# A change to a kernel

A Trainium2 kernel in Tile for eight cores. Each change is traced through the code before it is run; then its result is given, and at the end why.

## The inputs

From the reference program:

~~~python
kernel_name = 'mk_xattn_ffn_d1_seqx_r4_061976'
~~~

The reference program's inputs, by name, type and shape, before any split over the cores:

~~~text
x: bfloat16 [8, 256, 512]
ctx_2048: bfloat16 [8, 256, 512]
L0_xattn_Wq: bfloat16 [512, 512]
L0_xattn_Wk: bfloat16 [128, 512]
L0_xattn_Wv: bfloat16 [128, 512]
L0_xattn_Wfc: bfloat16 [512, 512]
L0_xattn_bfc: bfloat16 [512]
L0_ffn_gate_weight: bfloat16 [8, 512]
L0_ffn_gate_w: bfloat16 [8, 352, 512]
L0_ffn_up_w: bfloat16 [8, 352, 512]
L0_ffn_down_w: bfloat16 [8, 512, 352]
L0_ffn_sh_gate_w: bfloat16 [704, 512]
L0_ffn_sh_up_w: bfloat16 [704, 512]
L0_ffn_sh_down_w: bfloat16 [512, 704]
~~~

## The kernel

This version passes the check below.

~~~python
from contextlib import ExitStack
import concourse.bass as bass
import concourse.tile as tile
from concourse import mybir
from concourse.libnrt import PhysicalAddress, get_dma_mask_from_physical, logical_to_physical_core_id
from concourse.masks import make_identity
from concourse.kernels.custom_comms.operand import DstId, remote_transfer
BF = mybir.dt.bfloat16
F32 = mybir.dt.float32
ALU = mybir.AluOpType
ACT = mybir.ActivationFunctionType
AX = mybir.AxisListType
ENG = mybir.EngineType
GROUPS = [list(range(8))]
ALL = ("core_a", "core_b", "hbm")
P = 128
FC = [(0, 128), (128, 128), (256, 96)]
OVER = 1e34
VMAX = 1e3
SHIFT = 180.0
NK = 32
LIMIT = 64
PIECES = [(0, 1, 4, 0, 2), (1, 4, 8, 0, 1), (2, 4, 8, 1, 2)]
def input_shard_spec():
    return {
        "x": (ALL, None, None),
        "ctx_2048": (ALL, None, None),
        "L0_ffn_gate_w": (ALL, None, None),
        "L0_ffn_up_w": (ALL, None, None),
        "L0_ffn_down_w": (ALL, None, None),
        "L0_ffn_sh_gate_w": ("hbm", ("core_a", "core_b")),
        "L0_ffn_sh_up_w": ("hbm", ("core_a", "core_b")),
        "L0_ffn_sh_down_w": (("core_a", "core_b"), "hbm"),
    }
def _mask(arm, r):
    first = arm.logical - arm.logical % 8
    src, dst = (logical_to_physical_core_id(first + i, arm.node_id_4, trn_type="TRN2") for i in (r, 0))
    return src, dst, get_dma_mask_from_physical(src, dst)
def kernel(tc: tile.TileContext, ins: dict, outs: list) -> None:
    nc = tc.nc
    out = outs[0]
    x, ctx = ins["x"], ins["ctx_2048"]
    V, S, G, T = nc.vector, nc.scalar, nc.gpsimd, nc.tensor
    ORDERED = {ENG.PE, ENG.DVE, ENG.Activation}
    with ExitStack() as es:
        big = es.enter_context(tc.sbuf_pool(name="big", bufs=1))
        work = es.enter_context(tc.sbuf_pool(name="work", bufs=2))
        sEp = es.enter_context(tc.sbuf_pool(name="sE", bufs=8))
        stage = es.enter_context(tc.sbuf_pool(name="stage", bufs=1))
        st0_cm = tc.sbuf_pool(name="st0", bufs=1)
        st0 = st0_cm.__enter__()
        xs = big.tile([P, 2, 512], BF, name="xs")
        cs = st0.tile([P, 2, 512], BF, name="cs")
        wk = st0.tile([P, 512], BF, name="wk")
        wq = st0.tile([P, 4, 512], BF, name="wq")
        rx = big.tile([P, 8192], BF, name="rx")
        every = rx[:].rearrange("p (r t d) -> p r t d", r=8, t=2)
        wfc = rx[:, 0:2048].rearrange("p (a d) -> p a d", a=4)
        gw = rx[:, 2048:3584].rearrange("p (a d) -> p a d", a=3)
        uw = rx[:, 3584:5120].rearrange("p (a d) -> p a d", a=3)
        dw = rx[:, 5120:6528].rearrange("p (a d) -> p a d", a=4)
        sgu = stage.tile([P, 2, 3, 128], BF, name="sgu")
        sd = rx[:, 6528:6880]
        wv = rx[:, 6880:7392]
        bfcB = rx[:, 7392:7904]
        bfc = stage.tile([1, 512], BF, name="bfc")
        rw = stage.tile([8, 512], BF, name="rw")
        wqr = ins["L0_xattn_Wq"].rearrange("(a p) d -> p a d", p=P)
        nc.sync.dma_start(out=xs[:], in_=x[0].rearrange("(t p) d -> p t d", p=P))
        nc.scalar.dma_start(out=wk[:], in_=ins["L0_xattn_Wk"][:, :])
        nc.scalar.dma_start(out=cs[:], in_=ctx[0].rearrange("(t p) d -> p t d", p=P))
        nc.sync.dma_start(out=wq[:, 0:2], in_=wqr[:, 0:2])
        nc.sync.dma_start(out=wq[:, 2:4], in_=wqr[:, 2:4])
        nc.sync.dma_start(out=wv, in_=ins["L0_xattn_Wv"][:, :])
        for w, nm in enumerate(("L0_ffn_sh_gate_w", "L0_ffn_sh_up_w")):
            nc.sync.dma_start(out=sgu[:, w, 0:2, :], in_=ins[nm][0:256, :].rearrange("(a p) d -> p a d", p=P))
            nc.sync.dma_start(out=sgu[:96, w, 2, :], in_=ins[nm][256:352, :])
        nc.sync.dma_start(out=sd, in_=ins["L0_ffn_sh_down_w"][:, :])
        for wt_, nm in ((gw, "L0_ffn_gate_w"), (uw, "L0_ffn_up_w")):
            nc.sync.dma_start(out=wt_[:, 0:2, :], in_=ins[nm][0, 0:256].rearrange("(a p) d -> p a d", p=P))
        nc.sync.dma_start(out=dw, in_=ins["L0_ffn_down_w"][0].rearrange("(a p) f -> p a f", p=P))
        for wt_, nm in ((gw, "L0_ffn_gate_w"), (uw, "L0_ffn_up_w")):
            nc.sync.dma_start(out=wt_[:96, 2, :], in_=ins[nm][0, 256:352])
        nc.sync.dma_start(out=wfc, in_=ins["L0_xattn_Wfc"].rearrange("(a p) d -> p a d", p=P))
        nc.sync.dma_start(out=rw[:], in_=ins["L0_ffn_gate_weight"][:, :])
        nc.sync.dma_start(out=bfc[:], in_=ins["L0_xattn_bfc"][:].unsqueeze(0))
        nc.sync.dma_start(out=bfcB, in_=ins["L0_xattn_bfc"][:].partition_broadcast(P))
        dummy = st0.tile([P, 512], BF, name="dummy")
        identt = big.tile([P, P], BF, name="ident")
        ident = identt[:]
        Kp = big.tile([P, 8, 256], BF, name="Kp")
        KB = big.tile([P, 8, 4, NK], BF, name="KB")
        Qaug = big.tile([P, 2, 32, 32], BF, name="Qaug")
        selK = st0.tile([P, 8, 4, 32], BF, name="selK")
        shA = stage.tile([P, 1088], BF, name="shA")
        exA = [stage.tile([P, 8 * fn + 512], BF, name=f"exA{j}") for j, (f0, fn) in enumerate(FC)]
        V1 = big.tile([P, 2, 8, 17], BF, name="V1")
        nhalf = big.tile([P, 1], F32, name="nhalf")
        biasK = big.tile([P, 1], F32, name="biasK")
        V.memset(dummy[:], 0.0)
        G.memset(shA[:, 960:1088].bitcast(F32), 0.0)
        make_identity(nc, ident)
        G.memset(nhalf[:], -0.5)
        G.memset(selK[:].rearrange("p a b c -> p (a b c)").bitcast(F32), 0.0)
        G.memset(Qaug[:].rearrange("p a b c -> p (a b c)").bitcast(F32), 0.0)
        G.memset(Qaug[:, :, :, 17], SHIFT)
        ln, stats_done = {}, [False, False]
        def ln_stats(src, t, name):
            st = work.tile([P, 6], F32, name=name + "st")
            mv = work.tile([P, 2], F32, name=name + "mv")
            ve = work.tile([P, 1], F32, name=name + "ve")
            rs = work.tile([P, 1], F32, name=name + "rs")
            ln[name, t] = (mv, rs)
            V.bn_stats(out=st[:], in_=src)
            yield
            V.bn_aggr(out=mv[:], in_=st[:])
            yield
            V.tensor_scalar_add(ve[:], mv[:, 1:2], 1e-5)
            G.tensor_tensor(out=rs[:], in0=ve[:], in1=nhalf[:], op=ALU.pow)
        def evac(o, i, eng, scale=None):
            if eng == "v":
                if scale is None:
                    V.tensor_copy(o, i)
                else:
                    V.tensor_scalar_mul(o, i, scale)
            elif eng == "g":
                G.tensor_copy(o, i)
            elif scale is None:
                S.copy(o, i)
            else:
                S.mul(o, i, scale)
        xn = st0.tile([P, 2, 512], BF, name="xn")
        xnT = st0.tile([P, 4, 256], BF, name="xnT")
        cT = stage.tile([P, 4, 256], BF, name="cT")
        wkT = st0.tile([P, 4, P], BF, name="wkT")
        wvT = stage.tile([P, 4, P], BF, name="wvT")
        wqT = st0.tile([P, 4, 512], BF, name="wqT")
        kT = st0.tile([P, 256], BF, name="kT")
        wfcT = big.tile([P, 4, 512], BF, name="wfcT")
        rwT = big.tile([P, 4, 8], BF, name="rwT")
        a_sh = big.tile([P, 8, 1088], BF, name="a_sh")
        a_ex = [big.tile([P, 8, 8 * fn + 512], BF, name=f"a_ex{j}") for j, (f0, fn) in enumerate(FC)]
        QM0 = big.tile([P, 2, 8, 128], BF, name="QM0")
        cc_cm = tc.collective(replica_groups=GROUPS, sems=4,
                              shared_outs=[a_sh[:], a_ex[0][:], a_ex[1][:], a_ex[2][:]])
        cc = cc_cm.__enter__()
        sems = cc.sems
        arrivals = []
        def arrive():
            sem, inc, dst = arrivals.pop(0)
            cc.wait_inc(sem, inc, acquire=[dst])
        def bcast(i, dst, src):
            inc = cc.remote_dma_broadcast_einops(dst, src, remote_sem=sems[i], repeat="R p f -> S p R f")
            arrivals.append((sems[i], inc, dst))
        def tr4(pool, src, dst, n_in=P, n_out=P, eng="v", scale=None, name="ptr"):
            pt = pool.tile([P, 4, 128], BF, name=name)
            for k in range(4):
                T.transpose(pt[:n_out, k, 0:n_in], src(k), identt[:n_in, 0:n_in])
            yield
            evac(dst, pt[:n_out, :, 0:n_in], eng, scale)
        def run(g):
            for _ in g:
                pass
        def rows(w, *idx):
            return lambda k: w[idx + (slice(k * 128, (k + 1) * 128),)]
        def qtr(pool, t, c0, n, dst, name="pf", eng="v"):
            pt = pool.tile([P, 4, 128], BF, name=name)
            for c in range(n):
                T.transpose(pt[:, c, :], Qaug[:, t, 4 * (c0 + c):4 * (c0 + c) + 4, :].rearrange("p h s -> p (h s)"), ident)
            yield
            evac(dst, pt[:, 0:n, :], eng)
        SC = {"v": "v", "a": "a", "g": "v"}
        def f_sgu(pool, g):
            pt = pool.tile([P, 2, 352], BF, name="ptr")
            for w in range(2):
                for j, (f0, fn) in enumerate(FC):
                    T.transpose(pt[:, w, f0:f0 + fn], sgu[:fn, w, j, :], identt[:fn, 0:fn])
            yield
            evac(shA[:, 0:704].rearrange("p (w f) -> p w f", w=2), pt[:], g)
        def f_sd(pool, g):
            pt = pool.tile([P, 3, 128], BF, name="ptr")
            for j, (f0, fn) in enumerate(FC):
                T.transpose(pt[:fn, j, :], sd[:, f0:f0 + fn], ident)
            yield
            evac(shA[:, 704:960].rearrange("p (a d) -> p a d", a=2), pt[:, 0:2, :], "a", 0.5)
            evac(shA[:96, 960:1088], pt[:96, 2, :], "a", 0.5)
            bcast(0, a_sh[:], shA[:])
        with tc.psum_pool(name="ps0", bufs=3) as ps0, tc.psum_pool(name="psj", bufs=4) as psj, \
                tc.psum_pool(name="psd", bufs=1) as psd, tc.manual_schedule(engines=ORDERED):
            pd = psd.tile([P, 512], F32, name="pd")
            for _ in range(7):
                T.matmul(pd[:], dummy[:, 0:128], dummy[:], start=True, stop=True)
            V.memset(KB[:], 0.0)
            g0, g1 = ln_stats(xs[:, 0, :], 0, "ln1"), ln_stats(xs[:, 1, :], 1, "ln1")
            next(g0), next(g1)
            tk = tr4(ps0, rows(wk, slice(None)), wkT[:])
            next(tk)
            next(g0), next(g1)
            run(g0)
            V.tensor_copy(selK[:, :, :, 0:16], ident.rearrange("p (c d) -> p c d", c=8).unsqueeze(2).to_broadcast([P, 8, 4, 16]))
            run(tk)
            run(g1)
            tc0 = tr4(ps0, rows(cs, slice(None), 0), cT[:, :, 0:128], eng="a")
            tc1 = tr4(ps0, rows(cs, slice(None), 1), cT[:, :, 128:256])
            next(tc0), next(tc1)
            run(tc0), run(tc1)
            V.tensor_reduce(out=biasK[:], in_=ident.rearrange("p (r s) -> p r s", s=32)[:, :, 16:18],
                            op=ALU.add, axis=AX.XY, negate=True)
            V.tensor_scalar(xn[:, 0, :], xs[:, 0, :], ln["ln1", 0][0][:, 0:1], ln["ln1", 0][1][:], ALU.subtract, ALU.mult)
            tq = [tr4(ps0, rows(wq, slice(None), a), wqT[:, :, a * 128:(a + 1) * 128], eng="aava"[a]) for a in range(4)]
            next(tq[0])
            kps = psj.tile([P, 512], F32, name="pj")
            for k in range(4):
                T.matmul(kps[:, 0:256], wkT[:, k, :], cT[:, k, :], start=(k == 0), stop=(k == 3))
            run(tq[0])
            V.tensor_copy(kT[:], kps[:, 0:256])
            next(tq[1])
            V.tensor_scalar(xn[:, 1, :], xs[:, 1, :], ln["ln1", 1][0][:, 0:1], ln["ln1", 1][1][:], ALU.subtract, ALU.mult)
            run(tq[1])
            tx = [tr4(ps0, rows(xn, slice(None), t), xnT[:, :, t * 128:(t + 1) * 128], eng="v") for t in range(2)]
            next(tx[0])
            run(tx[0])
            def kproj(i):
                kp2 = psj.tile([P, 2, 256], F32, name="pj")
                for j in range(2):
                    T.matmul(kp2[:, j, :], selK[:, 2 * i + j, :, :].rearrange("p r s -> p (r s)"), kT[:], start=True, stop=True)
                if i % 2:
                    V.tensor_scalar_add(Kp[:, 2 * i:2 * i + 2, :], kp2[:], biasK[:])
                else:
                    S.activation(Kp[:, 2 * i:2 * i + 2, :], kp2[:], ACT.Identity, bias=biasK[:])
            kproj(0)
            next(tq[2])
            kproj(1)
            next(tq[3])
            run(tq[3])
            run(tq[2])
            next(tx[1])
            run(tx[1])
            sh = f_sgu(ps0, "a")
            next(sh)
            kproj(2)
            kproj(3)
            run(sh)
            for r in range(4):
                sl = slice(32 * r, 32 * r + 17)
                V.tensor_copy(KB[sl, :, r, :], Kp[sl, :, 0:NK])
            def qproj(t, eng):
                qps = psj.tile([P, 512], F32, name="pj")
                for k in range(4):
                    T.matmul(qps[:], xnT[:, k, t * 128:(t + 1) * 128], wqT[:, k, :], start=(k == 0), stop=(k == 3))
                evac(Qaug[:, t, :, 0:16], qps[:].rearrange("p (h d) -> p h d", d=16), eng)
            qproj(0, "a")
            run(f_sd(ps0, "a"))
            run(qtr(ps0, 0, 0, 4, QM0[:, 0, 0:4, :], name="ptr"))
            qproj(1, "a")
            run(qtr(ps0, 0, 4, 4, QM0[:, 0, 4:8, :], name="ptr"))
        G.memset(V1[:], 1.0)
        G.memset(exA[2][:, 768:1280].bitcast(F32), 0.0)
        st0_cm.__exit__(None, None, None)
        mid = es.enter_context(tc.sbuf_pool(name="mid", bufs=1))
        sA = es.enter_context(tc.sbuf_pool(name="sA", bufs=2))
        onesm = mid.tile([P, P], BF, name="onesm")
        ltri = mid.tile([P, P], BF, name="ltri")
        iotai = mid.tile([P, P], mybir.dt.int32, name="iotai")
        iota1 = mid.tile([P, P], BF, name="iota1")
        iota8 = mid.tile([P, 8], F32, name="iota8")
        gsb = mid.tile([P, 2, 8], F32, name="gsb")
        att = mid.tile([P, 2, 512], BF, name="att")
        attT = mid.tile([P, 4, 256], BF, name="attT")
        xsT = mid.tile([P, 4, 256], BF, name="xsT")
        xb = mid.tile([P, 2, 512], F32, name="xb")
        x1 = mid.tile([P, 2, 512], F32, name="x1")
        h = mid.tile([P, 2, 512], BF, name="h")
        hT = mid.tile([P, 4, 256], BF, name="hT")
        oh = mid.tile([P, 2, 8, 64], BF, name="oh")
        ohw = mid.tile([P, 2, 8, 64], BF, name="ohw")
        ohT = mid.tile([P, 2, 4, P], BF, name="ohT")
        hs = [mid.tile([P, 4, 512], BF, name=f"hs{t}") for t in range(2)]
        wg = mid.tile([P, 2, 4, 8], BF, name="wg")
        wg32 = mid.tile([P, 4, 8], F32, name="wg32")
        bfcT = mid.tile([P, 4], BF, name="bfcT")
        L0 = mid.tile([P, 2, 8], F32, name="L0")
        nsg = mid.tile([P, 8], F32, name="nsg")
        wt = mid.tile([P, 2, 8], BF, name="wt")
        Mb = mid.tile([P, 2, 8], BF, name="Mb")
        cnt = mid.tile([P, 2, 9], mybir.dt.int32, name="cnt")
        vmx = mid.tile([P, 1], F32, name="vmx")
        over = mid.tile([P, 2, 3], BF, name="over")
        cnt8 = mid.tile([P, 1], mybir.dt.int32, name="cnt8")
        smx = mid.tile([P, 2, 3], F32, name="smx")
        fin = mid.tile([P, 2, 512], BF, name="fin")
        def tables():
            G.memset(onesm[:], 1.0)
            G.memset(ltri[:], 1.0)
            G.affine_select(out=ltri[:], in_=ltri[:], compare_op=ALU.is_gt, fill=0.0, base=0, pattern=[[1, P]], channel_multiplier=-1)
            G.iota(iotai[:], [[1, P]], base=0, channel_multiplier=0)
            G.tensor_scalar_add(iota1[:], iotai[:], 1.0)
            G.tensor_copy(iota8[:], iotai[:, 0:8])
            G.memset(gsb[:], -3e38)
            for t in range(2):
                G.tensor_tensor(out=xb[:, t, :], in0=xs[:, t, :], in1=bfcB, op=ALU.add)
            G.memset(rx[:, 7904:8192].bitcast(F32), 0.0)
            for c0 in (3072, 4608):
                G.memset(rx[96:128, c0:c0 + 512].bitcast(F32), 0.0)
        tables()
        def f_v(pool, t):
            vps = pool.tile([P, 512], F32, name="pf")
            for k in range(4):
                T.matmul(vps[:, 0:128], cT[:, k, t * 128:(t + 1) * 128], wvT[:, k, :], start=(k == 0), stop=(k == 3))
            yield
            evac(V1[:, t, :, 0:16], vps[:, 0:128].rearrange("p (g d) -> p g d", g=8), "v")
        fills = [lambda p, g: tr4(p, rows(wv, slice(None)), wvT[:], eng=g, name="pf"),
                 lambda p, g: f_v(p, 0), lambda p, g: f_v(p, 1),
                 ]
        def f_gate(pool, j, fn, w, off, g):
            v = exA[j][:, 0:8 * fn].rearrange("p (k w f) -> p k w f", k=4, w=2)
            return tr4(pool, lambda k: w[:fn, j, k * 128:(k + 1) * 128], v[:, :, off, :], n_in=fn, eng=g, name="pf")
        def f_down(pool, j, f0, fn, g):
            yield from tr4(pool, lambda k: dw[:, k, f0:f0 + fn],
                           exA[j][:fn, 8 * fn:8 * fn + 512].rearrange("p (k f) -> p k f", k=4), n_out=fn, eng=SC[g], scale=0.5, name="pf")
            bcast(1 + j, a_ex[j][:], exA[j][:])
        for j, (f0, fn) in enumerate(FC):
            fills += [lambda p, g, j=j, fn=fn: f_gate(p, j, fn, gw, 0, g), lambda p, g, j=j, fn=fn: f_gate(p, j, fn, uw, 1, g),
                      lambda p, g, j=j, f0=f0, fn=fn: f_down(p, j, f0, fn, g)]
        def f_bfcT(pool, g):
            pt = pool.tile([P, 512], F32, name="pf")
            for k in range(4):
                T.matmul(pt[:, k:k + 1], bfc[0:1, k * 128:(k + 1) * 128], onesm[0:1, 0:1], start=True, stop=True)
            yield
            evac(bfcT[:], pt[:, 0:4], "v")
        def f_wg(pool, g):
            pt = pool.tile([P, 512], F32, name="pf")
            ptv = pt[:, 0:32].rearrange("p (i e) -> p i e", i=4)
            for i in range(4):
                for a in range(4):
                    T.matmul(ptv[:, i, :], wfc[:, a, i * 128:(i + 1) * 128], rwT[:, a, :], start=(a == 0), stop=(a == 3))
            yield
            V.tensor_copy(wg32[:], ptv)
            G.tensor_copy(wg[:, 0], wg32[:])
            G.tensor_tensor(out=wg[:, 1], in0=wg32[:], in1=wg[:, 0], op=ALU.subtract)
        def f_L0(pool, g):
            pt = pool.tile([P, 512], F32, name="pf")
            for k in range(4):
                T.matmul(pt[:, 16:24], onesm[:], rwT[:, k, :], start=(k == 0), stop=(k == 3))
            for t in range(2):
                for k in range(4):
                    T.matmul(pt[:, 8 * t:8 * t + 8], xsT[:, k, t * 128:(t + 1) * 128], rwT[:, k, :], start=(k == 0), stop=False)
                for k in range(4):
                    T.matmul(pt[:, 8 * t:8 * t + 8], bfcT[:, k:k + 1].to_broadcast([P, P]), rwT[:, k, :], start=False, stop=(k == 3))
            yield
            V.tensor_copy(L0[:], pt[:, 0:16].rearrange("p (t e) -> p t e", t=2))
            V.tensor_scalar_mul(nsg[:], pt[:, 16:24], -1.0)
        fills += [lambda p, g, a=a: tr4(p, rows(wfc, slice(None), a), wfcT[:, :, a * 128:(a + 1) * 128], eng=g, name="pf") for a in range(4)]
        fills += [lambda p, g: tr4(p, rows(rw, slice(None)), rwT[:], n_in=8, eng=g, name="pf"), f_bfcT,
                  lambda p, g: tr4(p, rows(xs, slice(None), 0), xsT[:, :, 0:128], eng=g, name="pf"),
                  lambda p, g: tr4(p, rows(xs, slice(None), 1), xsT[:, :, 128:256], eng=g, name="pf"), f_wg, f_L0]
        def chain_a(t, pool, name, eng):
            ta = tr4(pool, rows(att, slice(None), t), attT[:, :, t * 128:(t + 1) * 128], eng=eng, name=name)
            next(ta)
            yield "x"
            run(ta)
            yield "x"
            pp = pool.tile([P, 512], F32, name=name)
            for k in range(4):
                T.matmul(pp[:], attT[:, k, t * 128:(t + 1) * 128], wfcT[:, k, :], start=(k == 0), stop=(k == 3))
            lg = pool.tile([P, 512], F32, name=name)
            for k in range(4):
                for p in range(2):
                    T.matmul(lg[:, 0:8], attT[:, k, t * 128:(t + 1) * 128], wg[:, p, k, :],
                             start=(k == 0 and p == 0), stop=(k == 3 and p == 1))
            yield "x"
            V.tensor_tensor(out=x1[:, t, :], in0=pp[:], in1=xb[:, t, :], op=ALU.add)
            z1 = work.tile([P, 8], F32, name="z1")
            V.tensor_tensor(out=z1[:], in0=lg[:, 0:8], in1=L0[:, t, :], op=ALU.add)
            yield
            yield from ln_stats(x1[:, t, :], t, "ln2")
            stats_done[t] = True
            mv, rs = ln["ln2", t]
            z = work.tile([P, 8], F32, name="z")
            ln["z", t] = z
            V.scalar_tensor_tensor(out=z[:], in0=nsg[:], scalar=mv[:, 0:1], in1=z1[:], op0=ALU.mult, op1=ALU.add)
        def chain_pre(t, pool, name, e0, e1):
            yield from chain_a(t, pool, name, e0)
            yield "x"
            yield "x"
            make_h(t, V)
            cb = chain_b(t)
            next(cb)
            yield "x"
            yield "x"
            th = tr4(pool, rows(h, slice(None), t), hT[:, :, t * 128:(t + 1) * 128], eng=e1, name=name)
            next(th)
            yield "x"
            run(th)
            overflow(t)
            yield from cb
        def chain_post(t, pool, name, e1):
            r = rank(t, pool, name)
            next(r)
            yield "x"
            onehot(t, next(r))
            yield "x"
            for k in range(4):
                g = gather(t, k, pool, name, e1[k])
                next(g)
                yield "x"
                run(g)
            yield "x"
            ts = slotsT(t, pool, name, "v")
            next(ts)
            yield "x"
            run(ts)
        def make_h(t, eng):
            mv, rs = ln["ln2", t]
            eng.tensor_scalar(h[:, t, :], x1[:, t, :], mv[:, 0:1], rs[:], ALU.subtract, ALU.mult)
        def chain_b(t):
            mv, rs = ln["ln2", t]
            z = ln["z", t]
            V.tensor_reduce(out=gsb[:, t, 0:4], in_=z[:].rearrange("p (g e) -> p g e", e=2), op=ALU.max, axis=AX.X)
            yield
            g8 = work.tile([P, 8], F32, name="g8")
            V.max(out=g8[:], in_=gsb[:, t, :])
            yield
            pen = work.tile([P, 4], F32, name="pen")
            V.tensor_scalar(pen[:], gsb[:, t, 0:4], g8[:, 1:2], -1e30, ALU.is_lt, ALU.mult)
            le = work.tile([P, 8], F32, name="le")
            V.tensor_scalar(le[:], z[:], g8[:, 0:1], rs[:], ALU.subtract, ALU.mult)
            ex = work.tile([P, 8], F32, name="ex")
            sm = work.tile([P, 1], F32, name="sm")
            S.activation(ex[:], le[:], ACT.Exp, accum_out=sm[:])
            yield
            me = work.tile([P, 8], F32, name="me")
            V.tensor_tensor(out=me[:].rearrange("p (g e) -> p g e", e=2), in0=z[:].rearrange("p (g e) -> p g e", e=2),
                            in1=pen[:].unsqueeze(2).to_broadcast([P, 4, 2]), op=ALU.add)
            yield
            M = work.tile([P, 8], F32, name="Ma")
            for i in range(2):
                m8 = work.tile([P, 8], F32, name=f"m8{i}")
                V.max(out=m8[:], in_=me[:])
                yield
                ix = work.tile([P, 8], mybir.dt.uint32, name=f"ix{i}")
                V.max_index(out=ix[:], in_max=m8[:], in_values=me[:])
                yield
                ixf = work.tile([P, 1], F32, name=f"ixf{i}")
                V.tensor_copy(ixf[:], ix[:, 0:1])
                yield
                if i == 0:
                    V.tensor_scalar(M[:], iota8[:], ixf[:], None, ALU.is_equal)
                    rsm = work.tile([P, 1], F32, name="rsm")
                    V.reciprocal(rsm[:], sm[:])
                    yield
                    me2 = work.tile([P, 8], F32, name="me2")
                    V.scalar_tensor_tensor(out=me2[:], in0=M[:], scalar=-2e30, in1=me[:], op0=ALU.mult, op1=ALU.add)
                    me = me2
                    yield
                else:
                    V.scalar_tensor_tensor(out=Mb[:, t, :], in0=iota8[:], scalar=ixf[:], in1=M[:], op0=ALU.is_equal, op1=ALU.add)
                    yield
            V.scalar_tensor_tensor(out=wt[:, t, :], in0=ex[:], scalar=rsm[:], in1=Mb[:, t, :], op0=ALU.mult, op1=ALU.mult)
        def rank(t, pool, name):
            rk = pool.tile([P, 512], F32, name=name)
            T.matmul(rk[:, 0:8], ltri[:], Mb[:, t, :], start=True, stop=True)
            T.matmul(rk[:, 8:16], onesm[:], Mb[:, t, :], start=True, stop=True)
            T.matmul(rk[:, 16:19], onesm[:], over[:, t, :], start=True, stop=True)
            yield
            rp = work.tile([P, 8], BF, name="rp")
            V.scalar_tensor_tensor(out=rp[:], in0=rk[:, 0:8], scalar=1.0, in1=Mb[:, t, :], op0=ALU.add, op1=ALU.mult)
            V.tensor_scalar(cnt[:, t, 0:8], rk[:, 8:16], 1.0, 64.0, ALU.max, ALU.min)
            V.tensor_reduce(out=cnt[:, t, 8:9], in_=rk[:, 8:19], op=ALU.max, axis=AX.X)
            yield rp
        def overflow(t):
            V.tensor_copy(smx[:, t, 2:3], vmx[:])
            V.tensor_scalar(over[:, t, :], smx[:, t, :], OVER, 256.0, ALU.is_gt, ALU.mult)
        def onehot(t, rp):
            V.tensor_tensor(out=oh[:, t], in0=iota1[:, 0:64].unsqueeze(1).to_broadcast([P, 8, 64]),
                            in1=rp[:].unsqueeze(2).to_broadcast([P, 8, 64]), op=ALU.is_equal)
            G.tensor_tensor(out=ohw[:, t], in0=oh[:, t], in1=wt[:, t, :].unsqueeze(2).to_broadcast([P, 8, 64]), op=ALU.mult)
        def gather(t, k, pool, name, eng):
            pg = pool.tile([P, 512], F32, name=name)
            T.matmul(pg[:], h[:, t, k * 128:(k + 1) * 128], oh[:, t].rearrange("p e s -> p (e s)"), start=True, stop=True)
            yield
            evac(hs[t][:, k, :], pg[:], eng)
        def slotsT(t, pool, name, eng):
            ohf = ohw[:, t].rearrange("p e s -> p (e s)")
            return tr4(pool, lambda k: ohf[:, k * 128:(k + 1) * 128], ohT[:, t], eng=eng, name=name)
        with tc.psum_pool(name="psT", bufs=1) as psT,                 tc.psum_pool(name="psO", bufs=1) as psO, tc.psum_pool(name="psF", bufs=3) as psF:
            Es, ovs, QM1 = {}, {}, {}
            def stA(i):
                t, c = divmod(2 * i, 8)
                sp = psF.tile([P, 2, 4, NK], F32, name="pf")
                for j in range(2):
                    T.matmul(sp[:, j], QM0[:, t, c + j, :], KB[:, c + j], start=True, stop=True)
                V.reduce_max(out=Qaug[:, t, 4 * c:4 * c + 8, 16], in_=sp[:].rearrange("p j r k -> p (j r) k"), axis=AX.X)
            def stB(i):
                t, c = divmod(2 * i, 8)
                QM1[i] = work.tile([P, 2, 128], BF, name="QM1", bufs=3)
                return qtr(psF, t, c, 2, QM1[i][:])
            def stC(i):
                t, c = divmod(2 * i, 8)
                sts = [psT.tile([P, 2, 2, 128], F32, name=f"st{r}") for r in range(4)]
                for j in range(2):
                    for kt in range(2):
                        for r in range(4):
                            sl = slice(32 * r, 32 * r + 32)
                            T.matmul(sts[r][:, j, kt, :], Kp[sl, c + j, kt * 128:(kt + 1) * 128], QM1[i][sl, j, :],
                                     start=True, stop=True)
                for r in range(4):
                    E = sEp.tile([P, 2, 2, 128], BF, name="E")
                    S.activation(E[:], sts[r][:], ACT.Exp, scale=0.25)
                    Es[i, r] = E
            def stD(i):
                t, c = divmod(2 * i, 8)
                if c % 4 == 0:
                    ovs[i // 2] = psO.tile([P, 16, 17], F32, name="ov")
                ov = ovs[i // 2]
                for r in range(4):
                    E = Es.pop((i, r))
                    for j in range(2):
                        for kt in range(2):
                            T.matmul(ov[:, 4 * ((c + j) % 4) + r, :], E[:, j, kt, :], V1[:, kt, c + j, :],
                                     start=(kt == 0), stop=(kt == 1))
                if c % 4 == 2:
                    rc = work.tile([P, 16], F32, name="rc")
                    V.reciprocal(rc[:], ov[:, :, 16])
                    V.tensor_reduce(out=smx[:, t, c // 4:c // 4 + 1], in_=ov[:, :, 16], op=ALU.max, axis=AX.X)
                    V.tensor_tensor(out=att[:, t, (c // 4) * 256:(c // 4) * 256 + 256].rearrange("p (h d) -> p h d", d=16),
                                    in0=ov[:, :, 0:16], in1=rc[:].unsqueeze(2).to_broadcast([P, 16, 16]), op=ALU.mult)
            def f_vmx(pool, g):
                V.tensor_reduce(out=vmx[:], in_=V1[:].rearrange("p a b c -> p (a b c)"), op=ALU.max, axis=AX.X, apply_absolute_value=True)
                V.tensor_scalar_mul(vmx[:], vmx[:], OVER / VMAX)
                yield
            c0 = chain_pre(0, psF, "pf", "v", "a")
            fills.append(f_vmx)
            fills.insert(3, lambda p, g: qtr(p, 1, 0, 4, QM0[:, 1, 0:4, :], eng=g))
            fills.insert(9, lambda p, g: qtr(p, 1, 4, 4, QM0[:, 1, 4:8, :], eng=g))
            def fill(engs):
                for g in engs:
                    if fills:
                        run(fills.pop(0)(psF, g))
            def adv(nd=3):
                for _ in range(nd):
                    if next(c0, "x") == "x":
                        return
            def step(i):
                late = i >= LATE
                if i + 1 < 8:
                    stA(i + 1)
                if i < 8:
                    stC(i)
                if i >= 1:
                    stD(i - 1)
                if late:
                    adv()
                fill("va")
                if late:
                    adv()
                if i + 1 < 8:
                    b = stB(i + 1)
                    next(b)
                    run(b)
                if late:
                    adv()
                fill("vvvv")
                if late:
                    adv()
                    adv()
            LATE = 5
            with tc.manual_schedule(engines={ENG.PE, ENG.Pool}):
                stA(0)
                run(stB(0))
                for i in range(5):
                    step(i)
            with tc.manual_schedule(engines={ENG.Pool}):
                for i in range(5, 9):
                    step(i)
            assert not fills
            run(c0)
        def silu_mul(b):
            gv, uv = (x_[:, 0:384] for x_ in b)
            th = sA.tile([P, 384], F32, name="th")
            S.activation(th[:], gv, ACT.Tanh, scale=0.5)
            yield
            sl = sA.tile([P, 384], F32, name="sl")
            V.scalar_tensor_tensor(out=sl[:], in0=th[:], scalar=1.0, in1=gv, op0=ALU.add, op1=ALU.mult)
            a = sA.tile([P, 384], BF, name="a", bufs=3)
            V.tensor_tensor(out=a[:], in0=uv, in1=sl[:], op=ALU.mult)
            yield a
        def shared_gu(t, hb, b):
            for j in range(3):
                for w in range(2):
                    c0 = w * 352 + j * 128
                    for k in range(4):
                        T.matmul(b[w][:, j * 128:(j + 1) * 128], a_sh[:, 2 * k + hb, c0:c0 + 128], hT[:, k, t * 128:(t + 1) * 128],
                                 start=(k == 0), stop=(k == 3))
        def shared_down(hb, a, acc_, first):
            for j, (f0, fn) in enumerate(FC):
                T.matmul(acc_[:], a[:fn, j * 128:(j + 1) * 128], a_sh[:fn, hb::2, 704 + j * 128:832 + j * 128],
                         start=(first and j == 0), stop=False)
        def pair_gu(t, q, b, sr=None):
            for ei in range(2):
                e = 2 * q + ei
                for j, (f0, fn) in enumerate(FC):
                    for w in range(2):
                        for k in range(4):
                            c0 = k * 2 * fn + w * fn
                            o = b[w][:, (2 * j + ei) * 64:(2 * j + ei) * 64 + 64]
                            i_ = hs[t][:, k, e * 64:(e + 1) * 64]
                            if sr is not None:
                                o, i_ = o.shape_from_register(sr[e]), i_.shape_from_register(sr[e])
                            T.matmul(o, a_ex[j][:, e, c0:c0 + P], i_, start=(k == 0), stop=(k == 3))
        def pair_down(q, a, y):
            for j, (f0, fn) in enumerate(FC):
                for ei in range(2):
                    T.matmul(y[64 * ei:64 * ei + 64, :], a[:fn, (2 * j + ei) * 64:(2 * j + ei) * 64 + 64],
                             a_ex[j][:fn, 2 * q + ei, 8 * fn:8 * fn + 512], start=(j == 0), stop=(j == 2))
        def pair_scatter(t, q, y, acc_, eng, last):
            ys = sA.tile([P, 512], BF, name="ys")
            evac(ys[:], y[:], eng)
            yield
            T.matmul(acc_[:], ohT[:, t, q, :], ys[:], start=False, stop=last)
        with tc.psum_pool(name="psA", bufs=1) as psA, tc.psum_pool(name="psY", bufs=3) as psY, \
                tc.psum_pool(name="psG", bufs=1) as psG, tc.manual_schedule(engines={ENG.Pool}):
            acc = [psA.tile([P, 512], F32, name="acc")]
            gu = [[psG.tile([P, 512], F32, name=f"gu{b}{w}") for w in range(2)] for b in range(2)]
            for b in gu:
                for w in range(2):
                    T.matmul(b[w][:], Kp[:, 0, 0:128], Qaug[:, 0, 0:16, :].rearrange("p h s -> p (h s)"), start=True, stop=True)
            sr = [T.shape_register(e) for e in range(8)]
            def counts(t):
                _, regs = nc.values_load_multi_w_load_instructions(cnt[0:1, t, 0:8], engines=[ENG.PE], min_val=1, max_val=64,
                                                                   skip_runtime_bounds_check_because="clamped to 1..64 when written")
                for i in range(2):
                    T.move_shape(sr[4 * i:4 * i + 4], [[(1, v)] for v in regs[4 * i:4 * i + 4]])
            def chain1():
                yield from chain_pre(1, psY, "py", "v", "a")
                yield "x"
                yield from chain_post(1, psY, "py", "vava")
            c0, c1 = chain_post(0, psY, "py", "vava"), chain1()
            def adv(nd=3):
                for c in (c0, c1):
                    for _ in range(nd):
                        if next(c, "x") == "x":
                            break
            units = [(t, kind, q) for t in range(2) for kind, n in (("s", 2), ("p", 4)) for q in range(n)]
            N = len(units)
            flag = None
            gs, sc = {}, {}
            for n in range(N + 2):
                if n == 0:
                    arrive()
                if n == 2:
                    run(c0)
                    while not stats_done[1] and next(c1, "end") != "end":
                        pass
                    while arrivals:
                        arrive()
                    cc_cm.__exit__(None, None, None)
                    cc = es.enter_context(tc.collective(replica_groups=GROUPS, sems=3, shared_outs=[every]))
                if n < N:
                    t, kind, q = units[n]
                    if (kind, q) == ("p", 0):
                        run((c0, c1)[t])
                        if t == 1:
                            V.tensor_reduce(out=cnt8[:], in_=cnt[:, :, 8], op=ALU.max, axis=AX.X)
                            flag = nc.values_load(cnt8[0:1, :], min_val=0, max_val=1 << 20,
                                                  skip_runtime_bounds_check_because="a sum of counts")
                        counts(t)
                    b = gu[n % 2]
                    if kind == "s":
                        shared_gu(t, q, b)
                    else:
                        pair_gu(t, q, b, sr)
                    gs[n] = silu_mul(b)
                    next(gs[n])
                if 0 <= n - 1 < N:
                    a = next(gs[n - 1])
                adv()
                if n - 2 in sc:
                    for _ in sc.pop(n - 2):
                        pass
                    t2, kind2, q2 = units[n - 2]
                    if q2 == 3:
                        V.tensor_tensor(out=fin[:, t2, :], in0=acc[t2][:], in1=x1[:, t2, :], op=ALU.add)
                        acc.append(psA.tile([P, 512], F32, name="acc") if t2 == 0 else None)
                adv()
                if 0 <= n - 1 < N:
                    t1, kind1, q1 = units[n - 1]
                    if kind1 == "s":
                        shared_down(q1, a, acc[t1], q1 == 0)
                    else:
                        y = psY.tile([P, 512], F32, name="py")
                        pair_down(q1, a, y)
                        sc[n - 1] = pair_scatter(t1, q1, y, acc[t1], "a", q1 == 3)
                        next(sc[n - 1])
                adv()
        def general():
            with tc.psum_pool(name="gS", bufs=1) as gS, tc.psum_pool(name="gT", bufs=2) as gT,                     tc.psum_pool(name="gO", bufs=1) as gO, tc.psum_pool(name="gF", bufs=1) as gF:
                for i in range(16):
                    t, c = divmod(i, 8)
                    for r in range(4):
                        sl = slice(32 * r, 32 * r + 32)
                        sp = gS.tile([P, 512], F32, name=f"gs{r}")
                        T.matmul(sp[:, 0:256], QM0[sl, t, c, :], Kp[sl, c, :], start=True, stop=True)
                        V.reduce_max(out=Qaug[:, t, 4 * c + r:4 * c + r + 1, 16], in_=sp[:, 0:256], axis=AX.X)
                    qm = work.tile([P, 2, 128], BF, name="QM1", bufs=3)
                    run(qtr(gF, t, c, 1, qm[:, 0:1, :]))
                    if c % 4 == 0:
                        ov = gO.tile([P, 16, 17], F32, name="gov")
                    for r in range(4):
                        sl = slice(32 * r, 32 * r + 32)
                        st = gT.tile([P, 2, 128], F32, name="gst")
                        for kt in range(2):
                            T.matmul(st[:, kt, :], Kp[sl, c, kt * 128:(kt + 1) * 128], qm[sl, 0, :], start=True, stop=True)
                        E = sEp.tile([P, 2, 2, 128], BF, name="E")
                        S.activation(E[:, 0], st[:], ACT.Exp, scale=0.25)
                        for kt in range(2):
                            T.matmul(ov[:, 4 * (c % 4) + r, :], E[:, 0, kt, :], V1[:, kt, c, :], start=(kt == 0), stop=(kt == 1))
                    if c % 4 == 3:
                        rc = work.tile([P, 16], F32, name="rc")
                        V.reciprocal(rc[:], ov[:, :, 16])
                        V.tensor_tensor(out=att[:, t, (c // 4) * 256:(c // 4) * 256 + 256].rearrange("p (h d) -> p h d", d=16),
                                        in0=ov[:, :, 0:16], in1=rc[:].unsqueeze(2).to_broadcast([P, 16, 16]), op=ALU.mult)
            with tc.psum_pool(name="gA", bufs=1) as gA, tc.psum_pool(name="gY", bufs=3) as gY:
                acc = gA.tile([P, 512], F32, name="gacc")
                b = [gA.tile([P, 512], F32, name=f"ggu{w}") for w in range(2)]
                for t in range(2):
                    run(chain_a(t, gY, "gy", "v"))
                    make_h(t, V)
                    run(chain_b(t))
                    r = rank(t, gY, "gy")
                    next(r)
                    rpk = mid.tile([P, 8], BF, name=f"rpk{t}")
                    V.tensor_copy(rpk[:], next(r)[:])
                    run(tr4(gY, rows(h, slice(None), t), hT[:, :, t * 128:(t + 1) * 128], name="gy"))
                    for hb in range(2):
                        shared_gu(t, hb, b)
                        *_, a = silu_mul(b)
                        shared_down(hb, a, acc, hb == 0)
                    for lo in range(2):
                        if lo:
                            V.tensor_scalar_add(rpk[:], rpk[:], -64.0)
                        onehot(t, rpk)
                        for k in range(4):
                            run(gather(t, k, gY, "gy", "v"))
                        run(slotsT(t, gY, "gy", "v"))
                        for q in range(4):
                            pair_gu(t, q, b)
                            *_, a = silu_mul(b)
                            y = gY.tile([P, 512], F32, name="gy")
                            pair_down(q, a, y)
                            run(pair_scatter(t, q, y, acc, "v", lo == 1 and q == 3))
                    V.tensor_tensor(out=fin[:, t, :], in0=acc[:], in1=x1[:, t, :], op=ALU.add)
        with tc.If(flag > LIMIT):
            general()
        for arm in tc.SwitchCoreId([ENG.Pool]):
            rank = arm.logical % 8
            if rank:
                src_core, dst_core, mask = _mask(arm, rank)
                pa = PhysicalAddress.from_phys(dst_core)
                for i, r0, r1, t0, t1 in PIECES:
                    if r0 <= rank < r1:
                        cc.remote_dma_fused([remote_transfer(
                            dst_ids=[DstId(rid=pa.rid, pnc=pa.pnc)], dma_engine_mask=mask, remote_sem=cc.sems[i].sem,
                            src=fin[:, t0:t1, :], dst=every[:, rank, t0:t1, :])])
            else:
                cc.wait_entry_barrier(synchronizes=[every])
                for i, r0, r1, t0, t1 in PIECES:
                    n_inc = sum(bin(_mask(arm, r)[2]).count("1") for r in range(r0, r1))
                    cc.wait_inc(cc.sems[i], n_inc, acquire=[every[:, r0:r1, t0:t1, :]])
        nc.sync.dma_start(out=out[0].rearrange("(t p) d -> p t d", p=P), in_=fin[:])
        q = 0
        for i, r0, r1, t0, t1 in PIECES:
            for r in range(r0, r1):
                (nc.scalar, nc.sync)[q % 2].dma_start(out=out[r].rearrange("(t p) d -> p t d", p=P)[:, t0:t1], in_=every[:, r, t0:t1, :])
                q += 1
~~~

## The check

Each version is built for the chip and then run in the instruction-level simulator with its race detector on. The run must end, and the outputs must be finite and agree with the reference within bounds. A version can fail by a data race, a semaphore race, a deadlock, NaN or inf, wrong values, a read of memory that it has not written, or a refusal by the build. The simulator fills memory that was never written with NaN and refuses most reads of bytes that still belong to an earlier tile. Tile gives a tile its slot at its first write; tiles of one tag take their slots in the order in which the code first writes them, while other ready work may be reordered; a deadlock over slots is found when the kernel is built. The race detector takes semaphore waits and drains, with what follows from them, as order. Queue order serves between TensorE's matmuls and transposes, except in the row-tile case below; on another engine it does not order a compute instruction's write after an earlier compute instruction's read, whatever the distance. It also counts as data races, when nothing orders them, two engines on one PSUM bank and 32-partition quadrant, reads included; two matmuls from different row tiles of one tiling mode into one bank and quadrant; and two Pool instructions in which different Q7 cores both read or both write the same 16 partitions, the cores being counted from each operand's start partition. A wait on an engine's compute instruction covers its earlier compute instructions. Most reads of SBUF or PSUM bytes last written under another tensor's name are refused, padding included.

## Change 1, to the kernel above

~~~diff
--- before.py
+++ after.py
@@ -532,7 +532,7 @@
             c0 = chain_pre(0, psF, "pf", "v", "a")
             fills.append(f_vmx)
             fills.insert(3, lambda p, g: qtr(p, 1, 0, 4, QM0[:, 1, 0:4, :], eng=g))
-            fills.insert(9, lambda p, g: qtr(p, 1, 4, 4, QM0[:, 1, 4:8, :], eng=g))
+            fills.insert(7, lambda p, g: qtr(p, 1, 4, 4, QM0[:, 1, 4:8, :], eng=g))
             def fill(engs):
                 for g in engs:
                     if fills:
@@ -541,33 +541,34 @@
                 for _ in range(nd):
                     if next(c0, "x") == "x":
                         return
+            FILL = ["vvv", "vvvv", "vvvv", "vvvv", "vvvv", "vv", "vv", "vvvv", ""]
             def step(i):
-                late = i >= LATE
-                if i + 1 < 8:
-                    stA(i + 1)
+                def more():
+                    if i >= LATE:
+                        adv()
+                fs = list(FILL[i])
                 if i < 8:
                     stC(i)
+                if i + 1 < 8:
+                    run(stB(i + 1))
+                if i + 2 < 8:
+                    stA(i + 2)
+                if i == 0:
+                    fill(fs.pop(0))
+                    fill(fs.pop(0))
                 if i >= 1:
                     stD(i - 1)
-                if late:
-                    adv()
-                fill("va")
-                if late:
-                    adv()
-                if i + 1 < 8:
-                    b = stB(i + 1)
-                    next(b)
-                    run(b)
-                if late:
-                    adv()
-                fill("vvvv")
-                if late:
-                    adv()
-                    adv()
+                more()
+                while fs:
+                    fill(fs.pop(0))
+                    more()
+                more()
+                more()
             LATE = 5
             with tc.manual_schedule(engines={ENG.PE, ENG.Pool}):
                 stA(0)
                 run(stB(0))
+                stA(1)
                 for i in range(5):
                     step(i)
             with tc.manual_schedule(engines={ENG.Pool}):
~~~

### Trace

1. The diff by hunk.
   - Hunk 1 moves the `qtr(p, 1, 4, 4, ...)` insert from index 9 to 7 of `fills`. It touches `QM0[:, 1, 4:8]`, `Qaug` and tag "pf" of `psF` (3 bufs).
   - Hunk 2a adds `FILL`, a per-step count of fills, all on engine "v".
   - Hunk 2b reorders `step`: `stC(i)`, `stB(i+1)`, `stA(i+2)`, two early fills for i == 0, `stD(i-1)`, then fills alternating with `more()`. Touched are `Qaug` column 16, `QM1` (3 bufs), the `st{r}` and `ov` banks, and chain `c0`.
   - Hunk 2c adds `stA(1)` before the loop.

2. Hunk 1, the fill list. The base list holds `wv`, `f_v` 0 and `f_v` 1 (3), then gate, up and down for three chunks (9), four `wfc` transposes, and `rw`, `f_bfcT`, `xs` 0, `xs` 1, `f_wg`, `f_L0` (6). That is 22, and `f_vmx` makes 23. With the two inserts there are 25. The final indices are 0 `wv`, 1-2 `f_v`, 3 first `qtr`, 4-6 chunk 0, 7 second `qtr`, 8-10 chunk 1, 11-13 chunk 2, 14-17 `wfcT`, 18 `rwT`, 19 `f_bfcT`, 20-21 `xsT`, 22 `f_wg`, 23 `f_L0`, 24 `f_vmx`. The three `f_down` calls keep their relative order, so the `arrivals` queue is still sems 0, 1, 2, 3.

3. Hunk 2a, the counts. `FILL` sums to 3+4+4+4+4+2+2+4+0 = 27, against 25 fills, so `assert not fills` holds. The cumulative counts after steps 0 to 7 are 3, 7, 11, 15, 19, 21, 23, 25. Step 5 therefore runs indices 19 and 20, step 6 runs 21 and 22, and step 7 runs 23 and 24. In the earlier version each step took six, so all 25 were gone by the end of step 4, before `LATE = 5`.

4. Hunks 2b and 2c, the attention stages. Does any `stA` read `QM0` for t = 1 before its transpose? `stA(4)` is issued in step 2 and reads `QM0[:, 1, 0:2]`. Index 3 ran in step 1. `stA(6)` is issued in step 4 and reads `QM0[:, 1, 4:6]`. Index 7 ran in step 2. The opposite hazard is a transpose that picks up column 16 after `stA` filled it, since `QM0` must hold zero there. Column 16 for t = 1 is first written by `stA(4)` in step 2 for heads 0-7 and by `stA(6)` in step 4 for heads 16-23, both after the matching transpose. This part is sound.

5. Do `stB` and `stC` find their data? `stA(0)`, `stB(0)` and `stA(1)` precede the loop. Step 0 issues `stC(0)`, which reads `QM1[0]`, then `stB(1)`, which reads the maxima of `stA(1)`, then `stA(2)`. In step 3 they are `stC(3)`, `stB(4)`, `stA(5)`. In step 7 only `stC(7)` is left. `QM1[i+1]` is written while `QM1[i]` is being read, two tiles for three slots.

6. V1 before `stD(0)`: step 0 pops indices 0 and 1 before the `i >= 1` test and index 2 in the `while`. `stD(0)` comes in step 1. The memset and both `f_v` writes precede it, so `V1` is complete.

7. Slots of "pf" in steps 0 to 4: each `stA`, `stB` and fill writes one tile that VectorE evacuates with no need of a later TensorE instruction, and VectorE is not under the manual schedule there. Three slots suffice for that stretch.

8. Chain `c0` under the new `more()`. It calls `adv()` only for i >= 5. In step 5, `fs` holds two entries, so the order is: `stD(4)`, `more` #1, fill 19, `more` #2, fill 20, `more` #3, then #4 and #5. Each `adv` steps `c0` until a yielded "x", three steps at most.
   - #1 runs `next(ta)`, reading `att[:, 0]`. Its last part was written by `stD(3)` in step 4, so that is present.
   - #2 runs `run(ta)`, which fills `attT`.
   - #3 issues `pp`, reading `wfcT` (indices 14-17, done by step 4), and then `lg`.

9. What does `lg` read? The line is `T.matmul(lg[:, 0:8], attT[:, k, ...], wg[:, p, k, :], ...)`. Who has written `wg`? The only writers are in `f_wg`: `G.tensor_copy(wg[:, 0], wg32[:])` and `G.tensor_tensor(out=wg[:, 1], ...)`. `f_wg` is index 22, popped second in step 6. At `more` #3 of step 5 only indices 0 to 20 have run. The read therefore stands before the write in program order. Tile derives dependencies from the accesses as traced, so `f_wg`'s writes would be made to follow this read, not precede it. Freer scheduling of TensorE in steps 5 to 8 cannot reverse that.

10. Is `wg` initialised elsewhere? `wg = mid.tile(...)` has no memset, and `tables()` writes `onesm`, `ltri`, `iotai`, `iota1`, `iota8`, `gsb`, `xb` and parts of `rx`, not `wg`. Its pool `mid` was opened after `st0` closed, so its bytes are either fresh or last held another tile's data.

11. Other reads in the same state: `more` #4 executes `V.tensor_tensor(out=z1[:], in0=lg[:, 0:8], in1=L0[:, t, :], ...)` and, within the same `adv`, starts `ln_stats`. `L0` comes only from `f_L0`, index 23, in step 7, so it too is read before any write. `nsg` has the same writer and is read in step 5 or 6 by the `z` line. These follow the `wg` read.

12. Weighing. The attention reordering, slots and counts hold. The fault is the pacing: `c0` starts in step 5 while `f_wg` and `f_L0` now wait until steps 6 and 7. The read of unwritten `wg` is fixed by trace order and occurs on every schedule, on the main path. NaN or wrong logits would be only a consequence of it. A complaint at build about a tile read with no write is a lesser possibility. The forecast is a read of memory not yet written.

Verdict before the run: it reads memory that it has not written, or goes out of bounds (chance of passing: 3 in 100).

### Result

The version read memory that it had not written, or went out of bounds.

~~~text
concourse.bass_interp.WorkerFailure: Worker process crashed during simulation: 1 (exit code 1), 2 (exit code 1), 3 (exit code 1), 4 (exit code 1), 5 (exit code 1), 6 (exit code 1), 7 (exit code 1), 8 (exit code 1)
Worker 1 raised RuntimeError: Attempt to read data for sbuf tensor vmx_375 (id: 75) accessed memory that's uninitialized
(The other workers' errors are in this exception's `raised`, and on stderr.)
~~~

## Trying a fix

The message names `vmx`, which the trace did not. Its only writer is `f_vmx`, index 24 and last of the fills; cumulative `FILL` is 21 after step 5 and 23 after step 6, so it runs in step 7. `c0` gets five `adv` calls in step 5 and five in step 6, and the tenth runs `overflow(0)`, whose `V.tensor_copy(smx[:, t, 2:3], vmx[:])` thus precedes that write. That copy waits for no earlier product, so it likely ran ahead of the `wg`, `L0` and `nsg` reads of steps 9 and 11, which have the same fault. The new `FILL` set this off. All 25 fills must be traced before step 5, where `LATE` starts `c0`. Raising the first five counts does so and leaves the new stage order and the chain's start alone.

~~~diff
--- before.py
+++ after.py
@@ -542,5 +542,5 @@
                     if next(c0, "x") == "x":
                         return
-            FILL = ["vvv", "vvvv", "vvvv", "vvvv", "vvvv", "vv", "vv", "vvvv", ""]
+            FILL = ["vvvvv", "vvvvv", "vvvvv", "vvvvv", "vvvvv", "vv", "vv", "vvvv", ""]
             def step(i):
                 def more():
~~~

Five fills in each of steps 0 to 4 make 25, so `wg`, `L0`, `nsg` and `vmx` are all written before `c0` starts. The later entries find `fills` empty and only keep the `adv` count at 20. The two `qtr` fills move to steps 0 and 1, still before `stA(4)` and `stA(6)`. More fills now pass through three "pf" slots under ordered TensorE, but each is freed by its own evacuation. A hidden fault of the new stage order remains the main risk. Chance of passing: 90 in 100.

The patched version passed the check.

The pass confirms that the fills' pacing was the fault, and the patch cures it by tracing the writers first; the patched version was not run on a chip. "All 25 fills must be traced before step 5" is too strong: `f_vmx` is needed only before advance 10, and the chunk 2 fills feed nothing in `c0`. Given up are the late fills of steps 5 to 7. By count, `LATE = 7` would also serve (no run tested it).

## Why change 1 failed

Tile derives dependencies from the accesses in the order traced, so a write traced after a read cannot serve that read, and the check fails most reads of memory that the version has not written, that of `vmx` here among them. Before the change all 25 fills ended by step 4, ahead of `LATE`. Results on a chip would be wrong or unreliable too (not run): leftover bytes would enter the logits and the overflow flag.

The trace in hindsight. The forecast was right. Steps 3, 8 and 9 decided it: late fills against a chain that starts in step 5. The trace reached the cause by pacing but named `wg`, not the buffer of the message; it never followed `c0` past the `z` line to `overflow`. Step 11, "These follow the `wg` read", lists the other early reads without `vmx`. Step 12 names the `wg` read as the fault; the simulator met `vmx` first. The `wg`, `L0` and `nsg` faults of steps 9 and 11 are real in the printed order and absent from the patched version. The first result stopped before any output was compared, so it did not settle steps 4 to 6; its build, which finds a deadlock over slots, went through, as step 7 expected. The patched version passed with the same order of stages, which bears out steps 5 and 6; its `qtr` fills run a step earlier than step 4 counted, and its fills per step differ from those that step 7 judged.

To carry over. When deferred fill work is re-paced against a staged chain that starts at a fixed step, number every fill and every advance, and check for each buffer the chain reads that its fill is popped earlier in trace order.
